# Sync-queue order of the w1 weight loads, and pacing of the routed-token scatter against the score stream

A Trainium2 kernel in raw Bass, reviewed for correctness before it was run.

## The reference

~~~python
import numpy as np
import jax
import jax.numpy as jnp
def _softmax(x, axis=-1):
    return jax.nn.softmax(x, axis=axis)
def _gelu(x):
    return jax.nn.gelu(x, approximate=True)
def _silu(x):
    return jax.nn.silu(x)
def _sigmoid(x):
    return jax.nn.sigmoid(x)
def _layernorm(x, axis=-1, eps=1e-05):
    m = jnp.mean(x, axis=axis, keepdims=True)
    v = jnp.var(x, axis=axis, keepdims=True)
    return (x - m) / jnp.sqrt(v + eps)
def _scatter_add(tgt, idx, src, axis=0):
    return tgt.at[idx].add(src)
def _segment_sum(src, seg, n):
    return jax.ops.segment_sum(src, seg, n)
kernel_name = 'mk_xattn_ffn_d1_seqx_r4_842b16'
def setup_inputs(seed: int=0):
    np.random.seed(seed)
    _w = jnp.asarray
    def _rec_inputs():
        import jax
        import jax.numpy as jnp
        _rk = jax.random.key(seed)
        x = -0.0002928 + 1 * jax.random.normal(jax.random.fold_in(_rk, 1), (8, 512, 256), jnp.float32)
        _lenS = 512 - jax.random.randint(jax.random.fold_in(_rk, 7), (8,), 0, max(1, 512 // 4) + 1, jnp.int32)
        _lenS2 = 512 - jax.random.randint(jax.random.fold_in(_rk, 8), (8,), 0, max(1, 512 // 4) + 1, jnp.int32)
        _ctx_1024P = jax.random.normal(jax.random.fold_in(_rk, 11), (8, 16, 256), jnp.float32)
        _ctx_1024c = jax.random.dirichlet(jax.random.fold_in(_rk, 511), 0.3 * jnp.ones((16,), jnp.float32), (8, 512))
        _ctx_1024t = jnp.einsum('bsk,bkd->bsd', _ctx_1024c, _ctx_1024P)
        _ctx_1024t = _ctx_1024t * jax.lax.rsqrt(jnp.mean(jnp.square(_ctx_1024t)) + 1e-12) * 0.953939
        ctx_1024 = -1.39393e-06 + 0.999914 * (_ctx_1024t + 0.3 * jax.random.normal(jax.random.fold_in(_rk, 611), (8, 512, 256), jnp.float32))
        return (x, ctx_1024)
    x, ctx_1024 = _rec_inputs()
    def _L0_xattn_setup():
        import jax, jax.numpy as jnp
        import numpy as np
        D_MODEL = 256
        NUM_HEADS = 16
        D_HEAD = D_MODEL // NUM_HEADS
        def _split_heads(x):
            B, L, _ = x.shape
            return x.reshape(B, L, NUM_HEADS, D_HEAD).transpose(0, 2, 1, 3)
        key = jax.random.key(seed)
        ks = jax.random.split(key, 10)
        B, L = (2, 512)
        s = 1.0 / np.sqrt(D_MODEL)
        inp = {'x_q': jax.random.normal(ks[0], (B, L, D_MODEL), jnp.float32), 'x_kv': jax.random.normal(ks[1], (B, L, D_MODEL), jnp.float32), 'wq': jax.random.normal(ks[2], (D_MODEL, D_MODEL), jnp.float32) * s, 'bq': jnp.zeros((D_MODEL,), jnp.float32), 'wk': jax.random.normal(ks[3], (D_MODEL, D_MODEL), jnp.float32) * s, 'bk': jnp.zeros((D_MODEL,), jnp.float32), 'wv': jax.random.normal(ks[4], (D_MODEL, D_MODEL), jnp.float32) * s, 'bv': jnp.zeros((D_MODEL,), jnp.float32), 'wo': jax.random.normal(ks[5], (D_MODEL, D_MODEL), jnp.float32) * s, 'bo': jnp.zeros((D_MODEL,), jnp.float32)}
        return inp
    _L0_xattn_all = _L0_xattn_setup()
    _L0_xattn_in = {k: v for k, v in _L0_xattn_all.items() if k in ('wq', 'bq', 'wk', 'bk', 'wv', 'bv', 'wo', 'bo')}
    del _L0_xattn_all
    def _L0_ffn_setup():
        import jax, jax.numpy as jnp
        import numpy as np
        B, S, D, H, E, K = (4, 512, 256, 512, 8, 2)
        TEMP = 5.0
        EPS = 1e-09
        key = jax.random.key(seed)
        k_x, k_wg, k_w1, k_w2 = jax.random.split(key, 4)
        scale = 0.02
        return {'x': jax.random.normal(k_x, (B, S, D), dtype=jnp.float32), 'Wg': jax.random.normal(k_wg, (D, E), dtype=jnp.float32) * scale, 'bg': jnp.zeros((E,), dtype=jnp.float32), 'W1': jax.random.normal(k_w1, (E, D, H), dtype=jnp.float32) * scale, 'b1': jnp.zeros((E, H), dtype=jnp.float32), 'W2': jax.random.normal(k_w2, (E, H, D), dtype=jnp.float32) * scale, 'b2': jnp.zeros((E, D), dtype=jnp.float32)}
    _L0_ffn_all = _L0_ffn_setup()
    _L0_ffn_in = {k: v for k, v in _L0_ffn_all.items() if k in ('Wg', 'bg', 'W1', 'b1', 'W2', 'b2')}
    del _L0_ffn_all
    return {'x': x, 'ctx_1024': ctx_1024, 'L0_xattn_wq': _L0_xattn_in['wq'], 'L0_xattn_bq': _L0_xattn_in['bq'], 'L0_xattn_wk': _L0_xattn_in['wk'], 'L0_xattn_bk': _L0_xattn_in['bk'], 'L0_xattn_wv': _L0_xattn_in['wv'], 'L0_xattn_bv': _L0_xattn_in['bv'], 'L0_xattn_wo': _L0_xattn_in['wo'], 'L0_xattn_bo': _L0_xattn_in['bo'], 'L0_ffn_Wg': _L0_ffn_in['Wg'], 'L0_ffn_bg': _L0_ffn_in['bg'], 'L0_ffn_W1': _L0_ffn_in['W1'], 'L0_ffn_b1': _L0_ffn_in['b1'], 'L0_ffn_W2': _L0_ffn_in['W2'], 'L0_ffn_b2': _L0_ffn_in['b2']}
def reference(x, ctx_1024, L0_xattn_wq, L0_xattn_bq, L0_xattn_wk, L0_xattn_bk, L0_xattn_wv, L0_xattn_bv, L0_xattn_wo, L0_xattn_bo, L0_ffn_Wg, L0_ffn_bg, L0_ffn_W1, L0_ffn_b1, L0_ffn_W2, L0_ffn_b2):
    import jax
    import jax.numpy as jnp
    def _L0_xattn_ref(x_q, x_kv, wq, bq, wk, bk, wv, bv, wo, bo):
        import jax, jax.numpy as jnp
        import numpy as np
        D_MODEL = 256
        NUM_HEADS = 16
        D_HEAD = D_MODEL // NUM_HEADS
        def _split_heads(x):
            B, L, _ = x.shape
            return x.reshape(B, L, NUM_HEADS, D_HEAD).transpose(0, 2, 1, 3)
        q = _split_heads(x_q @ wq.T + bq)
        k = _split_heads(x_kv @ wk.T + bk)
        v = _split_heads(x_kv @ wv.T + bv)
        scale = 1.0 / jnp.sqrt(jnp.asarray(D_HEAD, q.dtype))
        scores = jnp.einsum('bhqd,bhkd->bhqk', q, k) * scale
        attn = jax.nn.softmax(scores, axis=-1)
        out = jnp.einsum('bhqk,bhkd->bhqd', attn, v)
        B, H, Lq, Dh = out.shape
        out = out.transpose(0, 2, 1, 3).reshape(B, Lq, H * Dh)
        return out @ wo.T + bo
    def _L0_ffn_ref(x, Wg, bg, W1, b1, W2, b2):
        import jax, jax.numpy as jnp
        import numpy as np
        B, S, D, H, E, K = (4, 512, 256, 512, 8, 2)
        TEMP = 5.0
        EPS = 1e-09
        logits = jnp.einsum('bsd,de->bse', x, Wg) + bg
        probs = jax.nn.softmax(logits / TEMP, axis=-1)
        vals, idx = jax.lax.top_k(probs, K)
        onehot = jax.nn.one_hot(idx, E, dtype=x.dtype)
        mask = jnp.einsum('bske,bsk->bse', onehot, vals)
        gates = mask / (jnp.sum(mask, axis=-1, keepdims=True) + EPS)
        h = jax.nn.gelu(jnp.einsum('bsd,edh->besh', x, W1) + b1[None, :, None, :], approximate=False)
        out = jnp.einsum('besh,ehd->besd', h, W2) + b2[None, :, None, :]
        y = jnp.einsum('bse,besd->bsd', gates, out)
        return y
    x = x + _L0_xattn_ref(_layernorm(x, axis=-1), ctx_1024, L0_xattn_wq, L0_xattn_bq, L0_xattn_wk, L0_xattn_bk, L0_xattn_wv, L0_xattn_bv, L0_xattn_wo, L0_xattn_bo)
    x = x + _L0_ffn_ref(_layernorm(x, axis=-1), L0_ffn_Wg, L0_ffn_bg, L0_ffn_W1, L0_ffn_b1, L0_ffn_W2, L0_ffn_b2)
    return x
_drawn_inputs = setup_inputs
def setup_inputs(seed=0):
    import zlib
    import numpy as np
    out = dict(_drawn_inputs(seed))
    spreads = {'L0_xattn_bq': (0.0, 0.353),
     'L0_xattn_bk': (0.0, 0.8),
     'L0_xattn_bv': (0.0, 0.1),
     'L0_xattn_bo': (0.0, 0.1),
     'L0_ffn_bg': (0.0, 0.1),
     'L0_ffn_b1': (0.0, 0.515),
     'L0_ffn_b2': (0.0, 0.1)}
    factors = {}
    for name, (base, spread) in spreads.items():
        noise = np.random.default_rng([zlib.crc32(name.encode()), seed]).standard_normal(out[name].shape)
        drawn = base * np.exp(spread * noise) if base else spread * noise
        out[name] = jnp.asarray(drawn.astype(out[name].dtype))
    for name, factor in factors.items():
        out[name] = (out[name] * factor).astype(out[name].dtype)
    return out
~~~

## The kernel before

This version passed the check below.

Parts that the change does not touch are left out, as marked.

~~~python
from contextlib import ExitStack
import concourse.bass as bass
import concourse.mybir as mybir
from concourse.alu_op_type import AluOpType as ALU
ACT = mybir.ActivationFunctionType
AX = mybir.AxisListType
F32 = mybir.dt.float32
F32R = mybir.dt.float32r
BF16 = mybir.dt.bfloat16
I32 = mybir.dt.int32
P = 128
B, S, D = 8, 512, 256
H, DH = 16, 16
NT = S // P
DC = D // P
HPG = 4
NG = H // HPG
G = NG * B
HPF = P // DH
EPS = 1e-5
SCALE = DH ** -0.5
HALF = 64
PARTS = 3
ROW_M = 3 * DH
NP = NT * HPG // 2
RINGS = 3
PREP = {(0, 1): "K0a", (0, 2): "K0b", (0, 3): "Q0a", (0, 5): "Q0b", (1, 1): "Q1", (1, 3): "K1a", (1, 4): "K1b",
        (2, 3): "V0", (2, 5): "V1"}
NEXT = {(2, 7): "XT0", (3, 1): "XT1", (3, 4): "CT0", (3, 6): "CT1"}
FIRST = {(0, 1): "CT0", (0, 2): "CT1", (0, 3): "K0a", (0, 4): "XT0", (0, 5): "K0b", (0, 6): "XT1", (0, 7): "Q0a", (1, 1): "Q0b",
         (1, 3): "Q1", (1, 5): "K1a", (1, 6): "K1b", (2, 3): "V0", (2, 5): "V1"}
POST = {(1, 5): "OP0", (1, 6): "OP1", (1, 7): "OP2", (2, 1): "OP3",
        (3, 3): "XG0", (3, 5): "XG1", (3, 7): "LG"}
LATE = {(0, 7): "PX"}
LAST_POST = {(1, 1): "OP0", (1, 3): "OP1", (1, 4): "OP2", (1, 5): "OP3",
             (2, 5): "XG0", (2, 7): "XG1", (3, 1): "LG", (3, 6): "PX"}
LAST_LATE = {(0, 7): "PX"}
LN = {(0, 3): "stats0", (0, 6): "stats1", (1, 0): "sums"}
LN2 = {(2, 0): "stats0", (2, 2): "stats1", (2, 3): "sums"}
LAST_LN2 = {(1, 4): "stats0", (1, 6): "stats1", (1, 7): "sums"}
ROUTE = {(0, 1): "softmax", (0, 2): "first", (0, 4): "second", (0, 5): "gates"}
LAST_ROUTE = {(0, 1): "softmax", (0, 2): "first", (0, 3): "second", (0, 4): "gates"}
LAST_ROUTE_POST = {(3, 2): "softmax", (3, 3): "first", (3, 4): "second", (3, 5): "gates"}
SPLIT = {("K", 0): 0, ("Q", 0): 1, ("Q", 1): 2, ("K", 1): 3}
E, TOPK, HID = 8, 2, 512
HC = HID // P
TEMP, GATE_EPS = 5.0, 1e-9
TOKENS = B * S
CAP = TOKENS + P
ROWS = E * CAP + P
GATE0, TOKEN, ROW_W = D, D + E, D + E + 1
NO_TOKEN = 1 << 20
TILES = (TOKENS * TOPK - E) // P + E
RING = 2
AHEAD = 8
def added_by(j):
    return 16 * (j // RING + 1)
def settle(eng, passed):
    eng.sem_inc(passed, 1)
class Chain:
    def __init__(self, eng, sem, length, n):
        self.eng, self.sem, self.length, self.base, self.k = eng, sem, length, length * n, 0
    def link(self, instruction):
        self.k += 1
        instruction.then_inc(self.sem, 1)
        self.eng.wait_ge(self.sem, self.base + self.k)
    def end(self):
        assert self.k == self.length, (self.k, self.length)
def units(i, g, p):
    u, out = NG * i + g, []
    if p == (2 if u == 0 else 0) and u + 1 < G:
        out.append(("MT", u + 1))
    last = i == B - 1
    for table, b in (((LAST_LATE if last else LATE), i - 2), ((LAST_POST if last else POST), i - 1),
                     ((FIRST if i == 0 else PREP), i + 1), (NEXT, i + 2)):
        if 0 <= b < B and (g, p) in table:
            out.append((table[g, p], b))
    return out
PRO_BANK = {"CT0": "x", "CT1": "pv", "K0a": 0, "XT0": 1, "XT1": 2, "Q0a": 3, "Q1": 4, "K1a": 5, "V0": "x", "V1": "pv"}
PROLOGUE = ("CT0", "CT1", "K0a", "XT0", "XT1", "Q0a", "Q1", "K1a", "V0", "V1")
EARLY = [(0, p) for p in range(NP)] + [(1, p) for p in range(NP // 2)]
WARM = 6
def times(name, b):
    return b if name[-1] == "b" else b + 1
def columns(name, b):
    return slice(0, S) if b == 0 else {"a": slice(0, S // 2), "b": slice(S // 2, S)}.get(name[2:], slice(0, S))
def ahead(u, p):
    if u == 0:
        rest = [(1, q) for q in range(NP // 2, NP)] + [(2, q) for q in range(NP)]
        return rest[2 * p:2 * p + 2] if p < NP // 2 else rest[p + NP // 2:p + NP // 2 + 1]
    return [(u + 2, p)] if u + 2 < G else []
def ring_order():
    order = [("MX", v, p) for v, p in EARLY]
    for u in range(G):
        for p in range(NP):
            order += [("ST", u, p)] + [("MX", v, q) for v, q in ahead(u, p)]
    return order
ORDER = ring_order()
PLACE = {op: n for n, op in enumerate(ORDER)}
def build(nc, x, ctx_kv, wqT, bq, wkT, bk, wvT, bv, woT, bo, wg, bg, w1, b1, w2, b2, out):
    with ExitStack() as stack:
        def sb(name, shape, dt=F32):
            return stack.enter_context(nc.sbuf_tensor(name, shape, dt))
        def sem(name):
            return stack.enter_context(nc.semaphore(name))
        with ExitStack() as unsplit:
            x_all = unsplit.enter_context(nc.sbuf_tensor("x_all", [P, B * NT, D], F32))
            w1_sb = unsplit.enter_context(nc.sbuf_tensor("w1_sb", [P, E, DC, HID], F32))
        w2_lo = sb("w2_lo", [P, E, HC, D], F32R)
        w1_lo = sb("w1_lo", [P, E, DC, HID], F32R)
        wg_sb = sb("wg_sb", [P, DC, E])
        bg_sb = sb("bg_sb", [P, E])
# ... lines 113 to 160 left out
        with ExitStack() as attention:
            def att(name, shape, dt=F32):
                return attention.enter_context(nc.sbuf_tensor(name, shape, dt))
# ... lines 164 to 212 left out
        ring = [stack.enter_context(nc.psum_tensor(f"ring{n}", [P, 2, S], F32)) for n in range(RINGS)]
        ps_pv = stack.enter_context(nc.psum_tensor("ps_pv", [P, S], F32))
        ps_x = stack.enter_context(nc.psum_tensor("ps_x", [P, S], F32))
# ... lines 216 to 222 left out
        q_dram = nc.dram_tensor("q_dram", (B, 2, PARTS * DH, 2, 2, 2, S), F32).ap()
        k_dram = nc.dram_tensor("k_dram", (B, 2, PARTS * DH, 2, 2, 2, S), F32).ap()
        o_dram = nc.dram_tensor("o_dram", (2 * NG, P, S), F32).ap()
        r_dram = nc.dram_tensor("r_dram", (DC, 2 * HPG, S), F32).ap()
        xs_dram = nc.dram_tensor("xs_dram", (ROWS, ROW_W), F32).ap()
# ... lines 228 to 240 left out
        max_full, max_free = sem("max_full"), sem("max_free")
        st_full, exp_done = sem("st_full"), sem("exp_done")
        pv_done, o_out = sem("pv_done"), sem("o_out")
        split_done = sem("split_done")
# ... lines 245 to 279 left out
        def _(sp):
            def load_x(b):
                sp.dma_start(x_all[:, b * NT:(b + 1) * NT, :], x_tiles[:, b * NT:(b + 1) * NT, :]).then_inc(x_in[b], 16)
            def load_w1(e):
                sp.dma_start(w1_sb[:, bass.ds(e, 1)], w1[bass.ds(e, 1)].rearrange("e (c p) h -> p e c h", p=P)).then_inc(w1_in, 16)
            def load_kv(b):
# ... lines 286 to 288 left out
            def load_stack(b, g):
                if b > 0:
                    sp.wait_ge(st_full, NP * (NG * (b - 1) + g + 1))
                    sp.wait_ge(max_full, NP * (NG * (b - 1) + g + 1))
                for dst, src, stored in ((k_st, k_dram, k_stored), (q_st, q_dram, q_stored)):
                    sp.wait_ge(stored, 16 * PARTS * (2 * b + g // 2 + 1))
                    settle(sp, passed_sp)
                    for h in range(2):
                        sp.dma_start(dst[HALF * h:HALF * h + ROW_M, 2 * g:2 * g + 2, :].bitcast(F32),
                                     src[bass.ds(b, 1), g // 2, :, g % 2, :, h, :].rearrange("o d r s -> (o d) r s")
                                     ).then_inc(stack_in[g], 16)
                if b > 0:
                    sp.dma_start(q_st[ROW_M::HALF, 2 * g:2 * g + 2, :].bitcast(F32).rearrange("o r (c d) -> o (r c) d", d=D),
                                 pad[0:2, 0:D].unsqueeze(1).to_broadcast([2, 2 * S // D, D])).then_inc(stack_in[g], 16)
            def store_parts(kind, b, f):
                n, dram, order, stored = ((1, k_dram, (qk_hi, qk_lo, qk_hi), k_stored) if kind == "K" else
                                          (0, q_dram, (qk_hi, qk_hi, qk_lo), q_stored))
                sp.wait_ge(split_done, 8 * b + 2 * (SPLIT[kind, f] + 1))
                settle(sp, passed_sp)
                for part, src in enumerate(order):
                    sp.dma_start(dram[bass.ds(b, 1), f, part * DH:(part + 1) * DH].rearrange("o d g r h s -> (o d g r h) s"),
                                 src[:, n, :].bitcast(F32)).then_inc(stored, 16)
            def put_max(b, g):
                v = NG * b + g
                sp.wait_ge(done["MT"], v + 1)
                sp.dma_start(q_st[ROW_M::HALF, 2 * g:2 * g + 2, :].bitcast(F32),
                             mT[:, v % 2, :].bitcast(F32)).then_inc(m_in[g], 16)
            def put_o(u):
                b, g = divmod(u, NG)
                sp.wait_ge(o_out, u + 1)
                sp.dma_start(o_dram[u % (2 * NG)], oT[:, u % 2, :]).then_inc(o_stored[u % 2], 16)
                if b > 0:
                    sp.wait_ge(recip_stored[g // 2], 16 * b)
                lo = HALF * (g % 2)
                sp.dma_start(den[lo:lo + HALF, g // 2, :], oT[DH::2 * DH, u % 2, :]).then_inc(den_in[g % 2], 16)
            def put_recip(b, c):
                sp.wait_ge(recip_done, DC * b + c + 1)
                sp.dma_start(r_dram[c].rearrange("h (a s) -> (h a) s", a=DH), den[:, c, :]).then_inc(recip_stored[c], 16)
            def fetch_o(b, c):
                u = NG * b + 2 * c + 1
                for w in (u - 1, u):
                    sp.wait_ge(o_stored[w % 2], 16 * (w // 2 + 1))
                if b > 0:
                    sp.wait_ge(full["OP3"], b)
                two = o_dram[(u - 1) % (2 * NG):(u - 1) % (2 * NG) + 2].rearrange("g (j n d) s -> n (g j) d s", n=2, d=DH)
                sp.dma_start(numT[:, c, :], two[0]).then_inc(o_in[c], 16)
                sp.wait_ge(recip_stored[c], 16 * (b + 1))
                sp.dma_start(recT[:, c, :], r_dram[c].unsqueeze(1).to_broadcast([2 * HPG, DH, S])).then_inc(o_in[c], 16)
            def store_out(b):
                for t in range(NT):
                    sp.wait_ge(done[f"OP{t}"], b + 1)
                sp.dma_start(out_tiles[:, b * NT:(b + 1) * NT, :],
                             x_all[:, b * NT:(b + 1) * NT, :]).then_inc(out_done, 16)
            def load_w2(e, last=False):
                sp.wait_ge(out_done, 16 * (e + 1))
                sp.wait_ge(xg_done, NT * (e + 1))
                sp.dma_start(x_all[:, e * NT:(e + 1) * NT, :],
                             w2[bass.ds(e, 1)].rearrange("o (c p) d -> p (o c) d", p=P)).then_inc(w2_last if last else w2_in, 16)
            def body(i):
                more = i + 1 < B
                if i + 2 < B:
                    load_kv(i + 2)
                if i + 3 < B:
                    load_x(i + 3)
                put_max(i, 1)
                if i > 0:
                    put_o(NG * i - 1)
                    load_stack(i, 3)
                    put_recip(i - 1, 1)
                if more:
                    store_parts("K", i + 1, 0)
                if i > 0:
                    fetch_o(i - 1, 1)
                if more:
                    store_parts("Q", i + 1, 0)
                put_max(i, 2)
                if more:
                    load_stack(i + 1, 0)
                put_o(NG * i)
                if more:
                    store_parts("Q", i + 1, 1)
                    store_parts("K", i + 1, 1)
                load_w1(i)
                put_max(i, 3)
                if more:
                    load_stack(i + 1, 1)
                put_o(NG * i + 1)
                if i > 0:
                    store_out(i - 1)
                put_recip(i, 0)
                fetch_o(i, 0)
                if more:
                    put_max(i + 1, 0)
                    load_stack(i + 1, 2)
                put_o(NG * i + 2)
                if i > 0:
                    load_w2(i - 1)
            load_x(0)
            sp.dma_start(wq_sb[:], wqT.rearrange("(c p) n -> p c n", p=P)).then_inc(qk_weights_in, 16)
            sp.dma_start(bq_sb[:], bq.rearrange("(c p) -> p c", p=P), allow_slow_non_contiguous=True).then_inc(qk_weights_in, 16)
            for dst, src in ((wv_sb, wvT), (wo_sb, woT)):
                sp.dma_start(dst[:], src.rearrange("(c p) n -> p c n", p=P)).then_inc(weights_in, 16)
            sp.dma_start(wg_sb[:], wg.rearrange("(c p) e -> p c e", p=P)).then_inc(weights_in, 16)
            for dst, src in ((bg_sb, bg), (bv_sb, bv), (bo_sb, bo)):
                sp.dma_start(dst[:], src.partition_broadcast(P)).then_inc(weights_in, 16)
            sp.wait_ge(ones_set, 4)
            for h in range(2):
                row = HALF * h + ROW_M
                sp.dma_start(k_st[row:row + 1, :, :].bitcast(F32), oT[0:1, 0, :].unsqueeze(1).to_broadcast([1, H // 2, S])).then_inc(ones_in, 16)
            load_x(1)
            store_parts("K", 0, 0)
            store_parts("Q", 0, 0)
            load_stack(0, 0)
            load_stack(0, 1)
            load_kv(1)
            store_parts("Q", 0, 1)
            store_parts("K", 0, 1)
            put_max(0, 0)
            load_stack(0, 2)
            load_stack(0, 3)
            load_x(2)
            sp.wait_ge(pool_const, 11)
            sp.dma_start(xs_dram[E * CAP:, :], pad[:]).then_inc(dummy_in, 16)
            for i in range(B):
                body(i)
            put_o(G - 1)
            put_recip(B - 1, 1)
            fetch_o(B - 1, 1)
            store_out(B - 1)
            load_w2(B - 1, last=True)
            sp.wait_ge(st_full, NP * G)
            sp.wait_ge(pv_done, NT * G)
            sp.dma_start(b1_sb[:], b1.rearrange("e h -> (e h)").partition_broadcast(P).rearrange("p (e h) -> p e h", e=E)).then_inc(b12_in, 16)
            sp.dma_start(b2_sb[:], b2.rearrange("e h -> (e h)").partition_broadcast(P).rearrange("p (e h) -> p e h", e=E)).then_inc(b12_in, 16)
            sp.wait_ge(pad_rows_done, 1)
            for e in range(E):
                row = sp.value_load(pad_rows[0:1, e:e + 1], min_val=0, max_val=ROWS - P)
                sp.dma_start(xs_dram[bass.ds(row, P), :], pad[:]).then_inc(padded, 16)
            sp.wait_ge(tab_done, 1)
            sp.wait_ge(dummy_in, 16)
            sp.wait_ge(scattered, 16 * TOPK * NT * B)
            sp.wait_ge(padded, 16 * E)
            def load_rows(j):
                if j >= AHEAD:
                    sp.wait_ge(f_added[j % RING], added_by(j - AHEAD))
                row = sp.value_load(row_tab[0:1, j:j + 1], min_val=0, max_val=ROWS - P)
                sp.dma_start(xs[:, j % AHEAD, :], xs_dram[bass.ds(row, P), :]).then_inc(xs_in[j % AHEAD], 16)
            for j in range(TILES):
                load_rows(j)
        @block.gpsimd
        def _(pool):
            nc.gpsimd.memset(ident[:], 0.0).then_inc(pool_chain, 1)
            pool.wait_ge(pool_chain, 1)
            nc.gpsimd.affine_select(out=ident[:], in_=ident[:], compare_op=ALU.not_equal, fill=1.0, base=0,
                                    pattern=[[-1, P]], channel_multiplier=1).then_inc(ident_set, 1)
            nc.gpsimd.memset(mhalf[:], -0.5).then_inc(pool_chain, 1)
            nc.gpsimd.memset(oT[0:1, 0, :], 1.0).then_inc(ones_set, 1)
            nc.gpsimd.memset(pad[:], 0.0).then_inc(ones_set, 1)
            nc.gpsimd.memset(q_st[:].bitcast(F32), 0.0).then_inc(ones_set, 1)
            pool.wait_ge(pool_chain, 2)
            pool.wait_ge(stats_done, 1)
            nc.gpsimd.tensor_tensor(rstd[:], veps[:], mhalf[:], ALU.pow).then_inc(rstd_done, 1)
            nc.gpsimd.memset(v_aug[:], 0.0).then_inc(pool_chain, 1)
            pool.wait_ge(pool_chain, 3)
            nc.gpsimd.memset(v_aug[:, :, :, DH:DH + 1], 1.0).then_inc(pool_chain, 1)
            pool.wait_ge(pool_chain, 4)
            nc.gpsimd.memset(before[:], 1.0).then_inc(pool_const, 1)
            pool.wait_ge(pool_const, 1)
            nc.gpsimd.affine_select(out=before[:], in_=before[:], compare_op=ALU.is_gt, fill=0.0, base=0,
                                    pattern=[[1, P]], channel_multiplier=-1).then_inc(pool_const, 1)
            nc.gpsimd.memset(ones_bf[:], 1.0).then_inc(pool_const, 1)
            nc.gpsimd.memset(seen[:], 0.0).then_inc(pool_const, 1)
            nc.gpsimd.memset(ones_e[:], 1.0).then_inc(pool_const, 1)
            for dst, pattern, base, across in ((region, [[CAP // 8, E]], 0, 0), (rank, [[-1, E]], E, 0),
                                               (tile_no, [[1, TILES]], 0, 0),
                                               (token, [[P, NT]], 0, 1)):
                nc.gpsimd.iota(dst[:], pattern, base=base, channel_multiplier=across,
                               allow_small_or_imprecise_dtypes=True).then_inc(pool_const, 1)
            pool.wait_ge(pool_const, 9)
            nc.gpsimd.tensor_scalar(region[:], region[:], 8.0, None, ALU.mult).then_inc(pool_const, 1)
            nc.gpsimd.memset(pad[:, TOKEN:TOKEN + 1].bitcast(I32), NO_TOKEN).then_inc(pool_const, 1)
            def ln2(b):
                pool.wait_ge(ln2_stats, b + 1)
                nc.gpsimd.tensor_tensor(rstd2[:], veps2[:], mhalf[:], ALU.pow).then_inc(rstd2_done, 1)
                if b > 0:
                    pool.wait_ge(scattered, 16 * TOPK * NT * b)
                    pool.wait_ge(full["XG1"], b)
                    pool.wait_ge(token_chain, 2 * b)
                else:
                    pool.wait_ge(pool_const, 11)
                nc.gpsimd.tensor_copy(xg[:, :, TOKEN].bitcast(I32), token[:]).then_inc(token_chain, 1)
                if b < B - 1:
                    pool.wait_ge(rstd2_done, b + 1)
                    for t in range(NT):
                        nc.gpsimd.tensor_scalar(xg[:, t, 0:D], x_all[:, b * NT + t, :], mv2[:, t, 0:1], rstd2[:, t:t + 1],
                                                ALU.subtract, ALU.mult).then_inc(xg_done, 1)
                pool.wait_ge(token_chain, 2 * b + 1)
                nc.gpsimd.tensor_scalar(token[:], token[:], float(S), None, ALU.add).then_inc(token_chain, 1)
            def scatter(b):
                pool.wait_ge(rows_done, b + 1)
                pool.wait_ge(token_chain, 2 * b + 1)
                settle(pool, passed_pool)
                for k in range(TOPK):
                    for t in range(NT):
                        pool.indirect_dma_start(out=xs_dram, out_offset=bass.IndirectOffsetOnAxis(ap=rows[:, k, t:t + 1], axis=0),
                                                in_=xg[:, t, :], in_offset=None).then_inc(scattered, 16)
            def ln(b):
                pool.wait_ge(stats_done, b + 1)
                nc.gpsimd.tensor_tensor(rstd[:], veps[:], mhalf[:], ALU.pow).then_inc(rstd_done, 1)
                pool.wait_ge(rstd_done, b + 1)
                pool.wait_ge(full["XT1"], b)
                for t in range(NT):
                    nc.gpsimd.tensor_scalar(xn[:, t, :], x_all[:, b * NT + t, :], mv[:, t, 0:1], rstd[:, t:t + 1],
                                            ALU.subtract, ALU.mult).then_inc(xn_done, 1)
            def add_bo(b):
                if b == 0:
                    pool.wait_ge(weights_in, 16 * 6)
                pool.wait_ge(xn_done, NT * (b + 1))
                xs = x_all[:, b * NT:(b + 1) * NT, :]
                nc.gpsimd.tensor_tensor(xs, xs, bo_sb[:].unsqueeze(1).to_broadcast([P, NT, D]), ALU.add).then_inc(bo_added, 1)
            def split(kind, b, f):
                n, k = 1 if kind == "K" else 0, 8 * b + 2 * SPLIT[kind, f]
                for part in (("",) if (kind, f) == ("Q", 1) else ("a", "b")):
                    pool.wait_ge(done[f"{kind}{f}{part}"], times(part or kind, b))
                pool.wait_ge((q_stored, k_stored)[n], 16 * PARTS * (2 * b + f))
                settle(pool, passed_pool)
                nc.gpsimd.tensor_copy(qk_hi[:, n, :], qk32[:, n, :]).then_inc(split_done, 1)
                pool.wait_ge(split_done, k + 1)
                nc.gpsimd.tensor_tensor(qk_lo[:, n, :], qk32[:, n, :], qk_hi[:, n, :].bitcast(F32),
                                        ALU.subtract).then_inc(split_done, 1)
            def place_v(b, g):
                if b == 0 and g == 0:
                    pool.wait_ge(weights_in, 16 * 6)
                if g == 0:
                    pool.wait_ge(done["V0"], b + 1)
                    pool.wait_ge(done["V1"], b + 1)
                if b > 0:
                    pool.wait_ge(pv_done, NT * (NG * (b - 1) + g) + NT)
                settle(pool, passed_pool)
                heads = slice(HPG * DH * g, HPG * DH * (g + 1))
                nc.gpsimd.tensor_tensor(
                    v_aug[:, :, HPG * g:HPG * (g + 1), 0:DH],
                    v_flat[:, :, heads].rearrange("p t (h d) -> p t h d", d=DH),
                    bv_sb[:, heads].rearrange("p (h d) -> p h d", d=DH).unsqueeze(1).to_broadcast([P, NT, HPG, DH]),
                    ALU.add).then_inc(v_in, 1)
            def body(i):
                if i > 0:
                    place_v(i, 3)
                if i + 1 < B:
                    split("K", i + 1, 0)
                    split("Q", i + 1, 0)
                if i + 2 < B:
                    ln(i + 2)
                if i + 1 < B:
                    split("Q", i + 1, 1)
                    split("K", i + 1, 1)
                if i > 1:
                    scatter(i - 2)
                if i > 0:
                    ln2(i - 1)
                if i + 2 < B:
                    add_bo(i + 2)
                if i + 1 < B:
                    for g in range(3):
                        place_v(i + 1, g)
                if i == B - 1:
                    scatter(i - 1)
            ln(1)
            for g in range(NG):
                place_v(0, g)
            add_bo(0)
            add_bo(1)
            for i in range(B):
                body(i)
            ln2(B - 1)
            scatter(B - 1)
            pool.wait_ge(out_done, 16 * B)
            token_bound = pool.to_reg(TOKENS - 1)
            pool.wait_ge(need_done, 1)
            def add_out(j):
                added = [16] * j if j < RING else [pool.value_load(
                    need[0:1, j:j + 1, r:r + 1].rearrange("p o r -> p (o r)"), min_val=16, max_val=16 * (TILES // RING + 1))
                    for r in range(RING)]
                for r, count in enumerate(added):
                    pool.wait_ge(f_added[r], count)
                pool.wait_ge(f_scaled, j + 1)
                settle(pool, passed_pool)
                pool.indirect_dma_start(
                    out=out, out_offset=bass.IndirectOffsetOnAxis(ap=xs[:, j % AHEAD, TOKEN:TOKEN + 1].bitcast(I32), axis=0),
                    in_=y_sb[:, j % RING, :], in_offset=None, bounds_check=token_bound, oob_is_err=False,
                    compute_op=ALU.add).then_inc(f_added[j % RING], 16)
            for j in range(TILES):
                add_out(j)
            for j in range(TILES - RING, TILES):
                pool.wait_ge(f_added[j % RING], added_by(j))
        @block.scalar
        def _(act):
            act.dma_start(kv[:], kv_tiles[:, 0:NT, :]).then_inc(kv_in, 16)
            act.dma_start(wk_sb[:], wkT.rearrange("(c p) n -> p c n", p=P)).then_inc(qk_weights_in, 16)
            act.dma_start(bk_sb[:], bk.rearrange("(c p) -> p c", p=P), allow_slow_non_contiguous=True).then_inc(qk_weights_in, 16)
            def misc(name, b):
                kind = name[:2]
                ps = bank_of(name, b)[1]
                act.wait_ge(full[name], times(name, b))
                if kind == "XT" or kind == "CT":
                    if b > 0:
                        act.wait_ge(full["Q1" if kind == "XT" else "V1"], b)
                    dst = (xnT if kind == "XT" else kvT)[:, int(name[2]), :]
                    nc.scalar.copy(dst, ps[:]).then_inc(done[name], 1)
                elif name[0] == "V":
                    if b > 0:
                        act.wait_ge(v_in, NG * b)
                    nc.scalar.copy(v_flat[:, 2 * int(name[1]):2 * int(name[1]) + 2, :],
                                   ps[:].rearrange("p (t d) -> p t d", d=D)).then_inc(done[name], 1)
                elif name[0] in "QK":
                    f = int(name[1])
                    earlier = 8 * b + 2 * SPLIT[name[0], 0] + 2 if f else 8 * (b - 1) + 2 * SPLIT[name[0], 1] + 2
                    if earlier > 0:
                        act.wait_ge(split_done, earlier)
                    half = columns(name, b)
                    if name[0] == "Q":
                        nc.scalar.activation(qk32[:, 0, half], ps[:, half], ACT.Identity, bias=bq_sb[:, f:f + 1],
                                             scale=SCALE).then_inc(done[name], 1)
                    else:
                        nc.scalar.activation(qk32[:, 1, half], ps[:, half], ACT.Identity,
                                             bias=bk_sb[:, f:f + 1]).then_inc(done[name], 1)
                elif kind == "MT":
                    if b >= 2:
                        act.wait_ge(m_in[(b - 2) % NG], 16 * ((b - 2) // NG + 1))
                    nc.scalar.copy(mT[:, b % 2, :], ps_x[0:HPG * NT, 0:P]).then_inc(done["MT"], 1)
                elif kind == "XG":
                    if b > 0:
# ... lines 621 to 633 left out
            def body(i):
                for g in range(NG):
                    u = NG * i + g
                    for p in range(NP):
                        kt, jp = divmod(p, 2)
                        act.wait_ge(st_full, NP * u + p + 1)
                        if jp == 0 and u > 0:
                            act.wait_ge(pv_done, NT * (u - 1) + kt + 1)
# ... lines 642 to 647 left out
                        for name, b in units(i, g, p):
                            if name not in ("PX", "LG") and name[:2] != "OP":
                                misc(name, b)
                        if (g, p) == (3, 1) and i == B - 1:
# ... lines 652 to 662 left out
            def high_w2(e):
                nc.scalar.copy(w2_hi[:, e], x_all[:, e * NT:(e + 1) * NT, :]).then_inc(w_hi_done, 1)
            act.wait_ge(st_full, NP * G)
            act.wait_ge(pv_done, NT * G)
            act.wait_ge(w2_in, 16 * (E - 1))
# ... lines 668 to 701 left out
        def _(dve):
            def reduce_max(v, p):
                kt, jp = divmod(p, 2)
                dve.wait_ge(max_full, NP * v + p + 1)
                if p == 0 and v >= 2:
                    dve.wait_ge(full["MT"], v - 1)
                nc.vector.tensor_reduce(negm[:, v % 2, :, jp, kt],
                                        ring[PLACE["MX", v, p] % RINGS][:], AX.X, ALU.max, negate=True).then_inc(max_free, 1)
            def ln(part, b):
# ... lines 711 to 717 left out
                elif part == "sums":
# ... lines 719 to 725 left out
                    dve.wait_ge(ln_chain, 3 * b + 3)
                    nc.vector.tensor_scalar(veps[:], mv[:, :, 1], EPS, None, ALU.add).then_inc(stats_done, 1)
            def apply_first():
                dve.wait_ge(rstd_done, 1)
# ... lines 730 to 750 left out
            def ln2(part, b):
# ... lines 752 to 759 left out
                else:
# ... lines 761 to 767 left out
                    dve.wait_ge(ln2_chain, 3 * b + 3)
                    nc.vector.tensor_scalar(veps2[:], mv2[:, :, 1], EPS, None, ALU.add).then_inc(ln2_stats, 1)
            def apply_last(b):
                dve.wait_ge(rstd2_done, b + 1)
# ... lines 772 to 780 left out
            def route_logits(b):
                if not (isinstance(b, int) and b == 0):
                    dve.wait_ge(exp_out, b)
                dve.wait_ge(full["LG"], b + 1)
# ... lines 785 to 867 left out
            def body(i):
                last = i == B - 1
                for g in range(NG):
                    u = NG * i + g
                    for p in range(NP):
                        if last and g >= 2:
                            e, low = divmod(NP * (g - 2) + p, 2)
                            if low:
                                low_w1(e)
# ... lines 877 to 936 left out
            v.tensor_copy(pad_rows[:], ends[:]).then_inc(pad_rows_done, 1)
            c.link(v.tensor_scalar(n_up[:], counts[:], float(P - 1), None, ALU.add))
            c.link(v.tensor_scalar(n_sh[:], n_up[:], P.bit_length() - 1, None, ALU.arith_shift_right))
            c.link(v.tensor_copy(n_tiles[:], n_sh[:]))
            dve.wait_ge(pad_rows_done, 1)
# ... lines 942 to 946 left out
            c.link(v.tensor_reduce(first_of[:], past_n[:], AX.X, ALU.add))
            c.link(v.tensor_scalar(e_tab[:], e_of[:], float(E - 1), None, ALU.min))
            c.link(v.tensor_scalar(live[:], e_of[:], float(E), float(P), ALU.is_lt, ALU.mult))
            for r in range(RING):
                v.tensor_scalar(need_up[:, :, r], first_of[:], float(RING - 1 - r), None, ALU.add).then_inc(need_chain, 1)
            dve.wait_ge(need_chain, RING)
            c.link(v.tensor_tensor(first_of[:], tile_no[:], first_of[:], ALU.subtract))
# ... lines 954 to 956 left out
            dve.sem_inc(tab_done, 1)
            v.tensor_scalar(need_sh[:], need_up[:], RING.bit_length() - 1, None, ALU.arith_shift_right).then_inc(need_chain, 1)
            dve.wait_ge(need_chain, RING + 1)
            v.tensor_scalar(need[:], need_sh[:], 1.0, 16.0, ALU.max, ALU.mult).then_inc(need_done, 1)
# ... lines 961 to 979 left out
            def take_y(j, e):
# ... lines 981 to 988 left out
                v.tensor_scalar(y_sb[:, j % RING, :], y_raw[:, j % 2, :],
                                xs[:, j % AHEAD, bass.ds(e + GATE0, 1)], None, ALU.mult).then_inc(f_scaled, 1)
            low_xt(0)
            low_xt(1)
# ... lines 993 to 1005 left out
        def _(pe):
# ... lines 1007 to 1013 left out
            def slot(n):
                if n >= RINGS:
                    kind, u, p = ORDER[n - RINGS]
                    pe.wait_ge(exp_done if kind == "ST" else max_free, NP * u + p + 1)
                else:
                    for k in (2 * n, 2 * n + 1):
# ... lines 1020 to 1032 left out
            def score_t(u, p):
# ... lines 1034 to 1038 left out
                for h in range(2):
                    lo = HALF * h
                    mm = nc.tensor.matmul(ps[:, h, :], k_st[lo:lo + HALF, 2 * g + jp, kt * P:(kt + 1) * P],
                                          q_st[lo:lo + HALF, 2 * g + jp, :], start=True, stop=True)
                mm.then_inc(st_full, 1)
            def pv(u, kt):
                b, g = divmod(u, NG)
                pe.wait_ge(exp_done, NP * u + 2 * (kt + 1))
                if kt == 0:
                    if u > 0:
# ... lines 1049 to 1054 left out
            def misc(name, b):
                if name == "MT":
                    ps = claim("MT", b)
                    pe.wait_ge(max_free, NP * (b + 1))
                    nc.tensor.transpose(ps[0:HPG * NT, 0:P], negm[:, b % 2].rearrange("p h j t -> p (h j t)"),
                                        ident[:]).then_inc(full["MT"], 1)
# ... lines 1061 to 1119 left out
            def body(i):
                for g in range(NG):
                    u = NG * i + g
                    for p in range(NP):
                        score_t(u, p)
                        for v, q in ahead(u, p):
# ... lines 1126 to 1142 left out
            for v, p in EARLY:
                score(v, p)
                if (v, p) == (0, NP - 1):
                    misc("MT", 0)
            pe.wait_ge(ones_in, 32)
# ... lines 1148 to 1202 left out
INPUTS = ["x", "ctx_1024", "L0_xattn_wq", "L0_xattn_bq", "L0_xattn_wk", "L0_xattn_bk", "L0_xattn_wv", "L0_xattn_bv",
          "L0_xattn_wo", "L0_xattn_bo", "L0_ffn_Wg", "L0_ffn_bg", "L0_ffn_W1", "L0_ffn_b1", "L0_ffn_W2", "L0_ffn_b2"]
def kernel(**inputs):
# ... lines 1206 to 1210 left out
    for name in INPUTS:
# ... lines 1212 to 1219 left out
        args.append(nc.dram_tensor(f"in_{name}", a.shape, mybir.dt.from_np(a.dtype), kind="ExternalInput").ap())
    out = nc.dram_tensor("out_0", (TOKENS, D), F32, kind="ExternalOutput").ap()
# ... lines 1222 to 1225 left out
~~~

## The change

The change smooths DMA traffic during the attention phase. Each batch's 512 KiB slice of `w1` is now loaded after the latency-critical max, stack, output and reciprocal transfers of the second half-batch. The eight indirect row scatters of an earlier batch are spread out, each released by one more score tile counted on `st_full`, starting at offset `SCATTER` in group 1. Arithmetic, layouts and total transfers stay the same.

~~~diff
--- before.py
+++ after.py
@@ -34,8 +34,9 @@
 LATE = {(0, 7): "PX"}
 LAST_POST = {(1, 1): "OP0", (1, 3): "OP1", (1, 4): "OP2", (1, 5): "OP3",
              (2, 5): "XG0", (2, 7): "XG1", (3, 1): "LG", (3, 6): "PX"}
 LAST_LATE = {(0, 7): "PX"}
+SCATTER = 5
 LN = {(0, 3): "stats0", (0, 6): "stats1", (1, 0): "sums"}
 LN2 = {(2, 0): "stats0", (2, 2): "stats1", (2, 3): "sums"}
 LAST_LN2 = {(1, 4): "stats0", (1, 6): "stats1", (1, 7): "sums"}
 ROUTE = {(0, 1): "softmax", (0, 2): "first", (0, 4): "second", (0, 5): "gates"}
@@ -367,17 +368,17 @@
                 put_o(NG * i)
                 if more:
                     store_parts("Q", i + 1, 1)
                     store_parts("K", i + 1, 1)
-                load_w1(i)
                 put_max(i, 3)
                 if more:
                     load_stack(i + 1, 1)
                 put_o(NG * i + 1)
                 if i > 0:
                     store_out(i - 1)
                 put_recip(i, 0)
                 fetch_o(i, 0)
+                load_w1(i)
                 if more:
                     put_max(i + 1, 0)
                     load_stack(i + 1, 2)
                 put_o(NG * i + 2)
@@ -483,14 +484,16 @@
                         nc.gpsimd.tensor_scalar(xg[:, t, 0:D], x_all[:, b * NT + t, :], mv2[:, t, 0:1], rstd2[:, t:t + 1],
                                                 ALU.subtract, ALU.mult).then_inc(xg_done, 1)
                 pool.wait_ge(token_chain, 2 * b + 1)
                 nc.gpsimd.tensor_scalar(token[:], token[:], float(S), None, ALU.add).then_inc(token_chain, 1)
-            def scatter(b):
+            def scatter(b, paced=None):
                 pool.wait_ge(rows_done, b + 1)
                 pool.wait_ge(token_chain, 2 * b + 1)
                 settle(pool, passed_pool)
                 for k in range(TOPK):
                     for t in range(NT):
+                        if paced is not None:
+                            pool.wait_ge(st_full, paced + NT * k + t)
                         pool.indirect_dma_start(out=xs_dram, out_offset=bass.IndirectOffsetOnAxis(ap=rows[:, k, t:t + 1], axis=0),
                                                 in_=xg[:, t, :], in_offset=None).then_inc(scattered, 16)
             def ln(b):
                 pool.wait_ge(stats_done, b + 1)
@@ -542,9 +545,9 @@
                 if i + 1 < B:
                     split("Q", i + 1, 1)
                     split("K", i + 1, 1)
                 if i > 1:
-                    scatter(i - 2)
+                    scatter(i - 2, NP * (NG * i + 1) + SCATTER)
                 if i > 0:
                     ln2(i - 1)
                 if i + 2 < B:
                     add_bo(i + 2)
~~~

## The check

The check is the build for the chip, then a run in the instruction-level simulator with its race detector on. The run must end, and the outputs must be finite and agree with the reference within bounds. The ways it can end:

A. it passes
B. a data race: two accesses to the same memory (SBUF, PSUM or DRAM) that nothing orders, a PSUM bank conflict among them
C. a semaphore race: a wait that different increments can meet, or an increment or clear that is not ordered with a wait and can change what the wait sees
D. deadlock or hang: instructions wait on each other for ever, whether the build finds the cycle, the simulator stops, or the run times out
E. NaN or inf turns up in an output or on the way
F. wrong values: finite, but they differ from the reference by more than the check allows
G. a read of memory that was never written or still holds another tile's data, or an access out of bounds
H. the build refuses the kernel: no space, an operand or instruction that the hardware rules do not allow, or a check of the builder such as low-precision accumulation
I. the chip stops the program with an error

## The review, before the run

**Scatter pacing.** `scatter(i - 2, NP * (NG * i + 1) + SCATTER)` waits for `st_full` values from 8(4i+1)+5 to 8(4i+1)+12.
- For i=7 that is 237 to 244. PE raises `st_full` to 8·32=256, so every target is reachable. PE is the only producer and counts in order, so no foreign increment can meet these waits.
- The last release is `score_t` at (g,p)=(2,3). The question is whether PE or ACT needs later Pool work before that point.
- `split` and `ln(i+2)` come before the scatter in Pool order. The `v_in >= NG*b` needed by V0 at (2,3) comes from `place_v(i, 3)` at the head of the body.
- `ln2(i-1)` feeds XG at (3,3), or at (2,5) in the last body. Both are after (2,3). In ordinary bodies its own statistics end at (2,3) anyway.
- `add_bo(i+2)` and `place_v(i+1, …)` serve the next batches.
- `xg` is protected as before: `ln2` waits `scattered, 16 * TOPK * NT * b`, and the scatter count is unchanged. No cycle found here.

**w1 buffer.** `w1_sb` shares its place with `w1_lo` through the closed `unsplit` stack. Nothing else appears to write it before the split in the last body, so moving the load adds no data overlap. Eight loads still give `w1_in` = 128.

**Position of the last load.** This is the place that deserves the least trust. `load_w1(i)` used to follow `put_o(NG*i)`, so slice 7 was issued early in group 1 of body 7. It now follows `put_max(7,3)`, `put_o(29)`, `store_out(6)`, `put_recip(7,0)` and `fetch_o(7,0)`. Those waits resolve as follows:
- `put_max(7,3)` needs MT 31, which is handled at (2,0).
- `put_o(29)` needs `o_out >= 30`. PV of unit 29 cannot end before exp of (29,7), so the output is evacuated during group 2.
- `store_out(6)` needs OP3 of batch 6 at (1,5), which is safe.
- `put_recip(7,0)` needs `recip_done >= 15`. That reciprocal needs `den_in` from the DMA inside `put_o(29)`. Pool's code is fully visible and contains no reciprocal, so DVE is the natural owner, some steps into group 2.
- `fetch_o(7,0)` then waits for the reciprocal's store.

The consumer is DVE: `if last and g >= 2` splits `e, low = divmod(NP * (g - 2) + p, 2)`. Slice 0 is therefore handled at (2,0)/(2,1), ahead of the rest of that step and ahead of any possible reciprocal for groups 0 and 1.

The `w1_in` wait itself is not shown. All eight loads share one semaphore and SP never waits on `w1_in` between them. The Trainium skill page "DMA: Bandwidth & Descriptors" says that when DMAs in flight share a semaphore, a later one's increments can fill an earlier one's count. This kernel avoids partial counts everywhere: `x_in[b]` is per batch, `w2_last` is separate from `w2_in`, and `weights_in` is awaited at its full 16·6. The likely wait is thus `w1_in >= 16 * E` before slice 0.

In that case DVE stops near (2,0) with `w1_in` at 112. SP waits for `o_out` 30 or `recip_done` 15, which DVE must produce later in its own program. The Trainium skill page "TensorE: Matmul & The Clock Gate" calls the Vector queue strict FIFO, so DVE cannot skip ahead. Neither engine moves again. Before the change, slice 7 needed only `put_o(28)`, so the loop was open.

If the wait is instead `16 * (e + 1)`, slice 7 is needed only at (3,6)/(3,7), and the new order works.

**Other points.** Bodies 0 to 6 have no `w1` consumer, so they run. Shapes, dtypes, PSUM banks and numerics are unchanged. Scatter rows and bounds are untouched.

Chances: A 25, B 3, C 3, D 65, E 0, F 1, G 1, H 1, I 1.

Forecast: D.

## The result

The version deadlocked.

~~~text
DeadlockException: Deadlock detected!
simulate(): machine quiescent with 41 timeline(s) still parked — deadlock:
  core 0 I-14141: parked on DeviceAcquire { device: Engine { engine: PE, component: WAIT_STAGE }, role: OTHER, parts: DeviceParts { mask: 65535, mode: 0 } }
  core 0 I-14141: parked on SemWait { wait: SyncWait { sync_type: semaphore, id: 165, ant_name: Some("exp_done"), wait_mode: sem_ge_imm, wait_value: Some(252), wait_reg: None }, receive_overhead_ns: 29 }
  core 0 I-14142: parked on DeviceAcquire { device: Engine { engine: PE, component: WAIT_STAGE }, role: OTHER, parts: DeviceParts { mask: 65535, mode: 0 } }
  core 0 I-14143: parked on DeviceAcquire { device: Engine { engine: PE, component: WAIT_STAGE }, role: OTHER, parts: DeviceParts { mask: 65535, mode: 0 } }
  core 0 I-14144: parked on DeviceAcquire { device: Engine { engine: PE, component: WAIT_STAGE }, role: OTHER, parts: DeviceParts { mask: 65535, mode: 0 } }
  core 0 I-14146: parked on DeviceAcquire { device: Engine { engine: PE, component: WAIT_STAGE }, role: OTHER, parts: DeviceParts { mask: 65535, mode: 0 } }
  core 0 I-14147: parked on DeviceAcquire { device: Engine { engine: PE, component: WAIT_STAGE }, role: OTHER, parts: DeviceParts { mask: 65535, mode: 0 } }
  core 0 I-14149: parked on DeviceAcquire { device: Engine { engine: PE, component: WAIT_STAGE }, role: OTHER, parts: DeviceParts { mask: 65535, mode: 0 } }
  core 0 I-14150: parked on DeviceAcquire { device: Engine { engine: PE, component: WAIT_STAGE }, role: OTHER, parts: DeviceParts { mask: 65535, mode: 0 } }
  core 0 I-14154: parked on DeviceAcquire { device: Engine { engine: PE, component: ISSUE_QUEUE }, role: OTHER, parts: DeviceParts { mask: 65535, mode: 0 } }
  core 0 I-2854: parked on SemWait { wait: SyncWait { sync_type: semaphore, id: 217, ant_name: Some("rows_done"), wait_mode: sem_ge_imm, wait_value: Some(7), wait_reg: None }, receive_overhead_ns: 8 }
  core 0 I-5706: parked on SemWait { wait: SyncWait { sync_type: semaphore, id: 212, ant_name: Some("exp_in"), wait_mode: sem_ge_imm, wait_value: Some(7), wait_reg: None }, receive_overhead_ns: 8 }
  core 0 I-5708: parked on DeviceAcquire { device: Engine { engine: Activation, component: WAIT_STAGE }, role: OTHER, parts: DeviceParts { mask: 65535, mode: 0 } }
  core 0 I-7718: parked on SemWait { wait: SyncWait { sync_type: semaphore, id: 224, ant_name: Some("w1_in"), wait_mode: sem_ge_imm, wait_value: Some(128), wait_reg: None }, receive_overhead_ns: 11 }
  core 0 I-938: parked on SemWait {
~~~

## The repair

A later version passed the same check. Against the failing version:

~~~diff
--- before.py
+++ after.py
@@ -18,34 +18,34 @@
 G = NG * B
 HPF = P // DH
 EPS = 1e-5
 SCALE = DH ** -0.5
 HALF = 64
 PARTS = 3
 ROW_M = 3 * DH
 NP = NT * HPG // 2
 RINGS = 3
-PREP = {(0, 1): "K0a", (0, 2): "K0b", (0, 3): "Q0a", (0, 5): "Q0b", (1, 1): "Q1", (1, 3): "K1a", (1, 4): "K1b",
+PREP = {(0, 1): "K0a", (0, 2): "K0b", (0, 3): "Q0a", (0, 5): "Q0b", (0, 7): "Q1", (1, 1): "K1a", (1, 3): "K1b",
         (2, 3): "V0", (2, 5): "V1"}
 NEXT = {(2, 7): "XT0", (3, 1): "XT1", (3, 4): "CT0", (3, 6): "CT1"}
 FIRST = {(0, 1): "CT0", (0, 2): "CT1", (0, 3): "K0a", (0, 4): "XT0", (0, 5): "K0b", (0, 6): "XT1", (0, 7): "Q0a", (1, 1): "Q0b",
          (1, 3): "Q1", (1, 5): "K1a", (1, 6): "K1b", (2, 3): "V0", (2, 5): "V1"}
 POST = {(1, 5): "OP0", (1, 6): "OP1", (1, 7): "OP2", (2, 1): "OP3",
         (3, 3): "XG0", (3, 5): "XG1", (3, 7): "LG"}
-LATE = {(0, 7): "PX"}
+LATE = {(1, 2): "PX"}
 LAST_POST = {(1, 1): "OP0", (1, 3): "OP1", (1, 4): "OP2", (1, 5): "OP3",
              (2, 5): "XG0", (2, 7): "XG1", (3, 1): "LG", (3, 6): "PX"}
 LAST_LATE = {(0, 7): "PX"}
 SCATTER = 5
-LN = {(0, 3): "stats0", (0, 6): "stats1", (1, 0): "sums"}
+LN = {(0, 3): "stats0", (0, 5): "stats1", (0, 6): "sums"}
 LN2 = {(2, 0): "stats0", (2, 2): "stats1", (2, 3): "sums"}
 LAST_LN2 = {(1, 4): "stats0", (1, 6): "stats1", (1, 7): "sums"}
-ROUTE = {(0, 1): "softmax", (0, 2): "first", (0, 4): "second", (0, 5): "gates"}
+ROUTE = {(0, 1): "softmax", (0, 2): "first", (0, 4): "second", (0, 7): "gates"}
 LAST_ROUTE = {(0, 1): "softmax", (0, 2): "first", (0, 3): "second", (0, 4): "gates"}
 LAST_ROUTE_POST = {(3, 2): "softmax", (3, 3): "first", (3, 4): "second", (3, 5): "gates"}
 SPLIT = {("K", 0): 0, ("Q", 0): 1, ("Q", 1): 2, ("K", 1): 3}
 E, TOPK, HID = 8, 2, 512
 HC = HID // P
 TEMP, GATE_EPS = 5.0, 1e-9
 TOKENS = B * S
 CAP = TOKENS + P
 ROWS = E * CAP + P
@@ -363,27 +363,30 @@
                 if more:
                     store_parts("Q", i + 1, 0)
                 put_max(i, 2)
                 if more:
                     load_stack(i + 1, 0)
                 put_o(NG * i)
                 if more:
                     store_parts("Q", i + 1, 1)
                     store_parts("K", i + 1, 1)
+                if not more:
+                    load_w1(i)
                 put_max(i, 3)
                 if more:
                     load_stack(i + 1, 1)
                 put_o(NG * i + 1)
                 if i > 0:
                     store_out(i - 1)
                 put_recip(i, 0)
                 fetch_o(i, 0)
-                load_w1(i)
+                if more:
+                    load_w1(i)
                 if more:
                     put_max(i + 1, 0)
                     load_stack(i + 1, 2)
                 put_o(NG * i + 2)
                 if i > 0:
                     load_w2(i - 1)
             load_x(0)
             sp.dma_start(wq_sb[:], wqT.rearrange("(c p) n -> p c n", p=P)).then_inc(qk_weights_in, 16)
             sp.dma_start(bq_sb[:], bq.rearrange("(c p) -> p c", p=P), allow_slow_non_contiguous=True).then_inc(qk_weights_in, 16)
@@ -540,19 +543,19 @@
                 if i + 1 < B:
                     split("K", i + 1, 0)
                     split("Q", i + 1, 0)
                 if i + 2 < B:
                     ln(i + 2)
                 if i + 1 < B:
                     split("Q", i + 1, 1)
                     split("K", i + 1, 1)
                 if i > 1:
-                    scatter(i - 2, NP * (NG * i + 1) + SCATTER)
+                    scatter(i - 2, NP * (NG * i + 1) + SCATTER if i < B - 1 else None)
                 if i > 0:
                     ln2(i - 1)
                 if i + 2 < B:
                     add_bo(i + 2)
                 if i + 1 < B:
                     for g in range(3):
                         place_v(i + 1, g)
                 if i == B - 1:
                     scatter(i - 1)
~~~

## Which parts matter

Each of these was run through the same check:

- the repair without its part at lines 27 to 27 (from `PREP = {(0, 1): "K0a", (0, 2): "K0b", (0, 3): "Q0a", (0, 5): "Q0b", (1`) of the failing version: passed the check
- the repair without its part at lines 39 to 42 (from `LN = {(0, 3): "stats0", (0, 6): "stats1", (1, 0): "sums"}`) of the failing version: passed the check
- the repair without its part at lines 549 to 549 (from `scatter(i - 2, NP * (NG * i + 1) + SCATTER)`) of the failing version: passed the check
- only the part of the repair at lines 372 to 372 (from `put_max(i, 3)`) of the failing version: failed with a data race ("RaceCondition: Single-core race (core 0) / READ(w1_sb) without proper synchronization with prior op WRITE(w1_sb) that updates w1_in to 144, but this READ only waited on w1_in >= 128. The prior op is SDMA packets on HWDGE queue of SP (qSPDynamicHW) engines 0,1,2,3,4,5,6,7,8,9,10,11,12,13,14,15 (#436 on engine 0). / Prior Instruction I-946 :  SP DMACopy out=[dt.float32@w1_sb_set+7168:[[8192, 128], [512, 2], [1, 512]]] in=[dt.float32@in_L0_ffn_W1_set+917504:[[512, 128], [65536, 2], [1, 512]]] queue=qSPDynamicHW mode=Copy oob_is_err=True cce_op=AluOpType.byp")
- the repair without its part at lines 380 to 380 (from `load_w1(i)`) of the failing version: failed with a data race ("RaceCondition: Single-core race (core 0) / READ(w1_sb) without proper synchronization with prior op WRITE(w1_sb) that updates w1_in to 144, but this READ only waited on w1_in >= 128. The prior op is SDMA packets on HWDGE queue of SP (qSPDynamicHW) engines 0,1,2,3,4,5,6,7,8,9,10,11,12,13,14,15 (#436 on engine 0). / Prior Instruction I-946 :  SP DMACopy out=[dt.float32@w1_sb_set+7168:[[8192, 128], [512, 2], [1, 512]]] in=[dt.float32@in_L0_ffn_W1_set+917504:[[512, 128], [65536, 2], [1, 512]]] queue=qSPDynamicHW mode=Copy oob_is_err=True cce_op=AluOpType.byp")
- only the part of the repair at lines 27 to 27 (from `PREP = {(0, 1): "K0a", (0, 2): "K0b", (0, 3): "Q0a", (0, 5): "Q0b", (1`) of the failing version: deadlocked, as before

## Why

**The fault.** The cause is the new place of `load_w1(i)` in SP's `body`: it now follows `put_recip(i, 0)` and `fetch_o(i, 0)`. Each call adds 16 to `w1_in`. The loads of bodies 0 to 6 give 112, and only `load_w1(7)` brings 128.

**The cycle, in code order.**
- DVE, last body: the printed lines handle `w1` slices from group 2 on (`if last and g >= 2:`). The tool shows a wait parked on `w1_in` ≥ 128, the full count. Its line is left out.
- SP, body 7: `put_max(7, 3)`, `put_o(29)`, `store_out(6)`, `put_recip(7, 0)`, `fetch_o(7, 0)`, and only then `load_w1(7)`. `put_recip(7, 0)` needs `recip_done` ≥ 2·7+0+1 = 15.
- The instruction raising that count is not printed. The deadlock implies it lies behind the `w1_in` wait, most simply later in DVE's own stream.

So DVE waits for SP's load, and SP waits for a reciprocal behind DVE's wait.

**Which SP wait.** The message breaks off at I-938, so it does not say. The rest narrows it:
- PE is parked on `exp_done` 252. That is `pv(31, 1)` (8·31+4), or the ring slot reused by `score_t(31, 6)`. Earlier PE waits of the same kind give `exp_done` ≥ 250.
- To reach that, ACT passed unit 31, p = 0, which needs `pv_done` ≥ 4·30+1 = 121, so `pv(30, 0)` had run. `ps_pv` must already have given up unit 29, so `o_out` ≥ 30 very probably held.
- MT 31 falls at unit 30, p = 0 on ACT, so `put_max(7, 3)` was free.
- The last body's OP steps are in group 1, so `store_out(6)` was free.

That leaves `recip_done` 15 and what follows from it.

**The other parked engines.** Pool's `rows_done` ≥ 7 is `scatter(6)`, called as `scatter(i - 1)` in body 7, after the paced `scatter(5)`. ACT waits for `exp_in` ≥ 7, by its name and count the router exponentials of batch 6. Its producer is not printed, but DVE does the routing steps. Both look downstream of DVE.

**The repair.** Two guards belong together.
- `if not more: load_w1(i)` before `put_max(i, 3)` issues slice 7 ahead of the held wait. This opens the cycle.
- `if more:` on the later call keeps the count at eight loads.

With only the first guard, slice 7 is loaded twice. The run fails as a race: the second write raises `w1_in` to 144, while the read waited for 128. In that run SP had reached the later load, so it had passed the waits that held it before. Removing the second guard from the full repair gives the same race. The pair changes the order itself and so cures the fault. Bodies 0 to 6 can keep the late position, because no `w1` reader is seen before the last body.

**Parts not needed for the pass.** With one part taken out at a time, the repair passes without the `PREP` part, without the `LN` to `ROUTE` part, and without dropping the scatter pacing in the last body. `PREP` alone deadlocks as before. Pool had already left the paced scatter, so the pacing was not the holder. The `LATE` change was not tested by removal (not run), but body 7 uses `LAST_LATE`, which is unchanged.

**Smallest repair.** Probably the two `load_w1` guards alone, not run as a pair without the rest.

**Not settled.** The evidence does not give SP's exact wait, the line that raises `recip_done`, or the exact step of DVE's wait.

## On a chip

On a chip this would hang and end in an execute timeout, because the cycle is made of semaphore waits on in-order engine streams and no timing opens it. This rests on the printed wait counts, SP order and the inferred place of the reciprocal, and on the Trainium skill page "Debugging Trainium Hangs", which lists unsatisfiable semaphore waits as a cause of hangs; the chip itself was not run.

## The review in hindsight

The forecast was right, and the cause was named. The deciding step was to follow what `load_w1(7)` now queues behind and to ask for the form of the hidden wait: "The likely wait is thus `w1_in >= 16 * E` before slice 0", with `w1_in` at 112. The tool printed exactly 128.

Clearing the scatter pacing was also right. Pool was parked on `rows_done` 7, one scatter call past the paced scatter.

One step was loose. The review left SP waiting "for `o_out` 30 or `recip_done` 15, which DVE must produce later in its own program". The `o_out` half very probably does not hold: PE's wait for 252 shows unit 31 under way, which needs `pv(30, 0)`, and that needs unit 29 evacuated from `ps_pv`. The printed line `act.wait_ge(pv_done, NT * (u - 1) + kt + 1)` gave part of this chain beforehand, though the owner of the evacuation was left out. That leaves the reciprocal wait and what follows from it.

## What to carry to other kernels

When a DMA moves later in an in-order queue, list every wait it now stands behind and check whether any is fed from behind the consumer of that DMA. Do this for the last trip separately: here no reader is seen during the first seven trips, and the eighth closed a cycle. A consumer waiting for the full count of a shared semaphore needs the last load even for its first slice. When the last trip gets its own call, guard the old call too, or the extra load can turn the deadlock into a race, as it did here.
